# A change to a kernel

A Trainium2 kernel in raw Bass. Each change is traced through the code before it is run; then its result is given, and at the end why.

## The inputs

From the reference program:

~~~python
kernel_name = 'mk_adaln_ffn_d4_seqx_r8_b45e89'
~~~

The reference program's inputs, by name, type and shape:

~~~text
x: float32 [4, 256, 256]
fside_BxSxS_0: float32 [4, 256, 256]
cond_512: float32 [4, 64]
L0_cond_w: float32 [256]
L0_cond_u: float32 [256]
L0_ffn_gate_w: float32 [32, 256]
L0_ffn_gate_bias: float32 [32]
L0_ffn_fc1_w: float32 [128, 256]
L0_ffn_fc2_w: float32 [256, 128]
L0_ffn_w1: float32 [32, 128, 128]
L0_ffn_w2: float32 [32, 128, 128]
L0_ffn_shared_up_w: float32 [512, 256]
L0_ffn_shared_down_w: float32 [256, 512]
L1_cond_w: float32 [256]
L1_cond_u: float32 [256]
L1_ffn_W1: float32 [1024, 256]
L1_ffn_B1: float32 [1024]
L1_ffn_W2: float32 [256, 1024]
L1_ffn_B2: float32 [256]
L2_cond_w: float32 [256]
L2_cond_u: float32 [256]
L2_ffn_gate_weight: float32 [8, 256]
L2_ffn_gate_up_proj: float32 [8, 1024, 256]
L2_ffn_down_proj: float32 [8, 256, 512]
L3_cond_w: float32 [256]
L3_cond_u: float32 [256]
L3_ffn_w1: float32 [1024, 256]
L3_ffn_w2: float32 [1024, 256]
L3_ffn_w3: float32 [256, 1024]
~~~

## The kernel

This version passes the check below. Parts that the changes do not touch are left out, as marked.

~~~python
from contextlib import ExitStack
import concourse.bass as bass
from concourse import mybir
F32 = mybir.dt.float32
F32R = mybir.dt.float32r
BF16 = mybir.dt.bfloat16
I32 = mybir.dt.int32
ALU = mybir.AluOpType
ACT = mybir.ActivationFunctionType
AX = mybir.AxisListType
P = 128
B, S, C = 4, 256, 256
TOK = B * S
NT = TOK // P
KC = C // P
NBLK = B * KC
# ... lines 17 to 20 left out
EG = E0 // G0
SH = 512
HID = 1024
E2, I2 = 8, 512
TOP2 = 2
NB = (TOP2 * TOK + E2 * (P - 1)) // P
NBW = 24
RING = 3
ROUND = 12582912.0
Q = 127.0
ROUTED_SCALE = 2.5
# ... lines 32 to 38 stand in the diff
    with ExitStack() as ctx:
        sems = {}
        def sem(name):
            if name not in sems:
                sems[name] = ctx.enter_context(nc.semaphore(name))
            return sems[name]
        cursor = [-(-nc.sbuf_base // 32) * 32]
        def sb(name, shape, dt=F32):
            size = 2 if dt == BF16 else 4
            for n in shape[1:]:
                size *= n
            t = nc.alloc_sbuf_tensor_at(name, shape, dt, offset=cursor[0])
            cursor[0] += -(-size // 32) * 32
            return t
        ident = sb("ident", [P, P])
        x = sb("x", [P, NT, C])
        kT = sb("kT", [P, NBLK, S])
        ekk = sb("ekk", [P, NBLK, 2, S])
# ... lines 57 to 63 stand in the diff
        cThi = sb("cThi", [P, KC, TOK], F32R)
        cTlo = sb("cTlo", [P, KC, TOK], F32R)
# ... lines 66 to 68 left out
        euk3 = sb("euk3", [P, NBLK, S])
        assert cursor[0] <= after_turned
        cursor[0] = after_turned
        b1bc = sb("b1bc", [P, HID])
        b2bc = sb("b2bc", [P, C])
# ... lines 74 to 82 left out
        low8 = sb("low8", [P, E2, E2])
        cw0 = sb("cw0", [P, NT, E0])
        cw2 = sb("cw2", [P, NT, E2])
        st = sb("st", [P, 12, NT])
        pt = sb("pt", [P, 8, 2])
        ws = sb("ws", [P, 24])
        mk = sb("mk", [P, NT + 2, E2], BF16)
        below = sb("below", [P, P], BF16)
        every = sb("every", [P, P], BF16)
        lane = sb("lane", [P, P], BF16)
        slab = sb("slab", [P, NBW])
# ... lines 94 to 99 stand in the diff
        sm_raw = sb("sm_raw", [P, KC, E0 + LAT + SH])
        sm_hi = sb("sm_hi", [P, KC, E0 + LAT + SH], F32R)
        sm_lo = sb("sm_lo", [P, KC, E0 + LAT + SH], F32R)
        downw = sb("downw", [P, SH // P, C])
        fc2w = sb("fc2w", [P, C])
# ... lines 105 to 119 left out
        gu = sb("gu", [P, RING, KC, 2 * I2])
        dn = sb("dn", [P, RING, I2 // P, C])
        region2 = cursor[0]
        cursor[0] = region
        gy = sb("gy", [P, B, 2, 2, C])
# ... lines 125 to 130 left out
        slab_of = sb("slab_of", [P, 2 * NT, NBW], BF16)
        slab_val = sb("slab_val", [P, 2 * NT, 2 * NBW], BF16)
        r2c = sb("r2c", [P, 2, NT, E2 * E2])
# ... lines 134 to 137 left out
        qf = sb("qf", [P, 2, C])
        qT = sb("qT", [P, 2, KC, P], BF16)
        xp = sb("xp", [P, 2, HID])
        gl = sb("gl", [P, 3, HID])
        q2T = sb("q2T", [P, 2, HID // P, P], BF16)
        junk = sb("junk", [P, HID])
        cursor[0] = max(cursor[0], slot_end)
        xb = sb("xb", [P, RING, C])
        yb = sb("yb", [P, 2, C])
        rtraw = sb("rtraw", [P, KC, E2])
        lgs = sb("lgs", [P, NT, E2])
        r2 = sb("r2", [P, 10, NT, E2])
        slots = sb("slots", [P, 5, 2, NT])
        nblk = sb("nblk", [P, 6, E2])
        owner = sb("owner", [P, NBW, E2])
        owner_f = sb("owner_f", [P, 2, NBW])
        owner_i = sb("owner_i", [P, NBW], I32)
        row_f = sb("row_f", [P, 4, NBW])
        row_i = sb("row_i", [P, NBW], I32)
        dest_i = sb("dest_i", [P, NBW], I32)
# ... lines 158 to 161 left out
        q1raw = sb("q1raw", [P, KC, HID])
        q2raw = sb("q2raw", [P, HID // P, C])
        q1w = sb("q1w", [P, KC, HID], BF16)
        q2w = sb("q2w", [P, HID // P, C], BF16)
        cursor[0] = region3
        traw = sb("traw", [P, KC * HID])
        tw = sb("tw", [P, 3, KC * HID], BF16)
        assert max(cursor[0], region3 + 24 * 1024) <= nc.sbuf_usable_end
        bank = [ctx.enter_context(nc.psum_tensor(f"bank{i}", [P, 512], F32)) for i in range(8)]
        def one(ap, spec, **kw):
            return ap.rearrange(spec, **kw)
        DONE = [NBLK, 3 * NBLK, 3 * NBLK, 4 * NBLK]
# ... lines 174 to 178 left out
            return bank[(2, 3, 5, 6)[n % 4]]
        def cond2_bank(b):
# ... lines 181 to 186 stand in the diff
            return bank[(4, 7)[half]][:, 0:2 * P]
        def down_bank(v):
# ... lines 189 to 191 left out
        def _(sp):
            for b in range(B):
                sp.dma_start(kT[:, 2 * b:2 * b + 2, :], kt_d[:, 2 * b:2 * b + 2, :]).then_inc(sem(f"kT_in{b}"), 16)
                if b == 0:
                    for dst, src in ((te, te_d), (wl, w_d), (ul, u_d)):
                        sp.dma_start(dst[:], src).then_inc(sem("small_in"), 16)
                if b < 2:
                    sp.dma_start(x[:, TH * b:TH * b + TH, :], x_d[:, TH * b:TH * b + TH, :]).then_inc(sem(f"x_in{b}"), 16)
            sp.dma_start(sm_raw[:], sm_d).then_inc(sem("sm_in"), 16)
            sp.dma_start(gbias[:], gbias_d).then_inc(sem("l0_in"), 16)
            sp.dma_start(downw[:], down_d).then_inc(sem("l0_in"), 16)
            sp.dma_start(fc2w[:], fc2_d).then_inc(sem("l0_in"), 16)
            for dst, src in ((q1raw, q1_d), (q2raw, q2_d)):
                sp.dma_start(dst[:], src).then_inc(sem("q_in"), 16)
            for dst, src in ((b1bc, q1b_d), (b2bc, q2b_d)):
                sp.dma_start(dst[:], src).then_inc(sem("qb_in"), 16)
            def expert_weights(i, o):
                eg = 2 * i + o
                wait(sp, sem("w1_split"), eg - 1)
                sp.dma_start(w1raw[:, o, :], w1_d[:, eg, :]).then_inc(sem(f"w1_in{o}"), 16)
                wait(sp, sem("y_done"), 8 * eg - 8)
# ... lines 213 to 219 stand in the diff
            sp.dma_start(rtraw[:], rt_d).then_inc(sem("rt_in"), 16)
            for b in range(B):
                sp.wait_ge(sem("cond_ready"), 8 + b + 1)
                sp.dma_start(cond_d.rearrange("(t p) c -> p t c", p=P)[:, 2 * b:2 * b + 2, :],
                             cond[:, 2 * b:2 * b + 2, :]).then_inc(sem("cond_out"), 16)
            def ternary_in(m):
                if m == 0:
                    sp.wait_ge(sem("x2_ready"), NT)
                wait(sp, sem("t_quant"), m)
                sp.dma_start(traw[:], (t1_d, t2_d, t3_d)[m]).then_inc(sem("t_in"), 16)
            def block_weights(b):
                e = sp.value_load(owner_i[0:1, b:b + 1], min_val=0, max_val=E2 - 1)
                wait(sp, sem("up_done"), b - RING + 1)
                sp.dma_start(gu[:, b % RING, :, :], gu_d[bass.ds(e, 1), :, :, :].rearrange("o p k n -> p (o k) n")
                             ).then_inc(sem(f"gu_in{b % RING}"), 16)
                wait(sp, sem("d_done"), b - RING + 1)
                sp.dma_start(dn[:, b % RING, :, :], dn_d[bass.ds(e, 1), :, :, :].rearrange("o p k n -> p (o k) n")
# ... lines 237 to 242 stand in the diff
            sp.wait_ge(sem("y_out0"), 16 * ((NB + 1) // 2))
            sp.wait_ge(sem("y_out1"), 16 * (NB // 2))
            for b in range(B):
                for k in range(2):
                    rows_k = y_d[k * TOK + 2 * P * b:k * TOK + 2 * P * b + 2 * P, :]
                    sp.dma_start(gy[:, b, k, :, :], rows_k.rearrange("(t p) c -> p t c", p=P)).then_inc(sem(f"gy_in{b}"), 16)
            for t in range(NT):
                sp.wait_ge(sem("x4_ready"), t + 1)
                sp.dma_start(out_d[:, t, :], x[:, t, :]).then_inc(sem("out_done"), 16)
            sp.wait_ge(sem("out_done"), 16 * NT)
        @block.gpsimd
# ... lines 254 to 261 stand in the diff
            pool.memset(bw[:], 0.0).then_inc(sem("bw_zero"), 1)
# ... lines 263 to 268 stand in the diff
                               pattern=[[-1, P]], channel_multiplier=1).then_inc(sem("ident_ready"), 1)
            for low, n in ((low4, G0), (low8, E2)):
                pool.affine_select(out=low[:], in_=low[:], compare_op=ALU.is_gt, fill=0.0, base=0,
# ... lines 272 to 278 stand in the diff
                pool.iota(slab[:], [[1, NBW]], base=0, channel_multiplier=0, **kw).then_inc(sem("route_consts"), 1)
                pool.iota(edge[:], [[P, E2]], base=0, channel_multiplier=0, **kw).then_inc(sem("route_consts"), 1)
                pool.iota(tile_no[:], [[1, 2 * NT]], base=0, channel_multiplier=0, **kw).then_inc(sem("route_consts"), 1)
                pool.iota(spare[:], [[P, NBW]], base=2 * TOK + 1, channel_multiplier=1, **kw).then_inc(sem("route_consts"), 1)
                pool.iota(lane1[:], [[0, 1]], base=1, channel_multiplier=1, **kw).then_inc(sem("route_consts"), 1)
            def wkv_sums(n, blk, p):
                wait_alone("eu_ready", n + 1)
                pool.tensor_tensor(eu[:, p, 0, :], eu[:, p, 1, :], kT[:, blk, :], ALU.mult).then_inc(sem("euv_ready"), 1)
                for d, part in ((1, "den"), (0, "num")):
                    wait_alone("scan_" + part, n + 1)
                    pool.tensor_tensor(fw[:, p, d, :], fw[:, p, d, :], bw[:, p, d, :], ALU.add).then_inc(sem("both_" + part), 1)
# ... lines 290 to 293 left out
            for n in range(NBLK):
                wkv_sums(n, n, n % 2)
            route_consts()
            def split_w1(i, o):
                eg = 2 * i + o
                wait_alone(f"w1_in{o}", 16 * (i + 1))
                wait_alone("z_ready", 8 * eg - 8)
                pool.tensor_scalar(w1hi[:, o, :], w1raw[:, o, :], 1.0, 0.0, ALU.mult, ALU.add).then_inc(sem("w1_high"), 1)
                wait_alone("w1_high", eg + 1)
# ... lines 303 to 306 left out
            def expert_steps(i, last):
                for o in range(4):
                    q = 4 * i + o
# ... lines 310 to 320 stand in the diff
                                           ).then_inc(sem("q_round"), 1)
                    if last and o < 2:
                        pool.wait_ge(sem("q_round"), o + 1)
# ... lines 324 to 330 stand in the diff
                p = t % 2
                pool.wait_ge(sem(known), t // TH + 1)
                wait(pool, sem(free), t - 1)
                pool.tensor_scalar(qf[:, p, :], cond[:, t, :], scale[:, t:t + 1], ROUND, ALU.mult, ALU.add
# ... lines 335 to 338 left out
            for t in range(NT):
                if t + 3 < NT:
# ... lines 341 to 350 stand in the diff
            def gather_block(b):
                wait(pool, sem("xbt_ready"), b - RING + 1)
                pool.indirect_dma_start(xb[:, b % RING, :], None, cond_d,
                                        bass.IndirectOffsetOnAxis(ap=row_i[:, b:b + 1], axis=0)
                                        ).then_inc(sem(f"xb_in{b % RING}"), 16)
            def scatter_block(b):
                pool.wait_ge(sem("y_ready"), b + 1)
                pool.indirect_dma_start(y_d, bass.IndirectOffsetOnAxis(ap=dest_i[:, b:b + 1], axis=0), yb[:, b % 2, :], None
                                        ).then_inc(sem(f"y_out{b % 2}"), 16)
            def late_value(i):
                n = 3 * NBLK + i
# ... lines 362 to 364 left out
            def late_sum(i, d, part):
                n, p = 3 * NBLK + i, i % 2
                pool.wait_ge(sem("scan_" + part), n + 1)
                pool.tensor_tensor(fw[:, p, d, :], fw[:, p, d, :], bw[:, p, d, :], ALU.add).then_inc(sem("both_" + part), 1)
# ... lines 369 to 375 left out
            pool.wait_ge(sem("routed"), ROUTED["rows"])
            pool.wait_ge(sem("cond_out"), 16 * B)
            for b in range(RING):
                gather_block(b)
            for b in range(NB):
                if b + RING < NB:
                    gather_block(b + RING)
                if b == 2:
                    pool.wait_ge(sem("routed"), ROUTED["dest"])
                if b >= 2:
                    scatter_block(b - 2)
                if b < 2 * NBLK:
# ... lines 388 to 395 stand in the diff
            scatter_block(NB - 1)
# ... lines 397 to 418 left out
            for t in range(NT):
# ... lines 420 to 427 left out
                pool.tensor_tensor(st[:, 1, t:t + 1], st[:, 0, t:t + 1], ws[:, 23:24], ALU.mult).then_inc(sem("h3_scale"), 1)
        @block.scalar
        def _(act):
# ... lines 431 to 433 left out
            act.activation(wl[:], wl[:], ACT.Exp, scale=-1.0).then_inc(sem("wl_ready"), 1)
            act.wait_ge(sem("wl_ready"), 2)
            act.wait_ge(sem("te_sum"), 1)
            act.activation(tfb[:, 1, :], tfb[:, 0, :], ACT.Exp, scale=-1.0).then_inc(sem("te_exp"), 1)
# ... lines 438 to 442 left out
            def side_exp(b):
                act.wait_ge(sem("kmin_ready"), b + 1)
                act.activation(ekk[:, 2 * b:2 * b + 2, 1, :], ekk[:, 2 * b:2 * b + 2, 1, :], ACT.Exp).then_inc(sem("ek_ready"), 1)
# ... lines 446 to 510 left out
            def relu_scaled(q, i, o, j):
                eg = 2 * i + o // 2
                t = TH * (o % 2) + j
                wait(act, sem("h0_ready"), 4 * q + j - 1)
                wait(act, sem("z_ready"), 4 * q + j + 1)
# ... lines 516 to 522 stand in the diff
                wait(act, sem("t_ready"), 4 * q + e + 1)
                act.activation(hT[:, e % 2, :], bank[6 + e % 2][:], ACT.Copy).then_inc(sem("hT_ready"), 1)
            def latent_copy(s):
                act.wait_ge(sem("y_done"), 8 * EG - 4 + 4 * s)
# ... lines 527 to 532 left out
            def expert_steps(i, last):
                for o in range(4):
# ... lines 535 to 544 left out
                    wkv_exp(NBLK + q, o % 2)
# ... lines 546 to 548 left out
                    hT_copy(q, 3)
                    if more2:
# ... lines 551 to 557 stand in the diff
            def l1_first(t):
                p = t % 2
                act.wait_ge(sem("q1t_ready"), t + 1)
                wait(act, sem("m1_ready"), t - 1)
                act.activation(qT[:, p, :, :], bank[4][:, 0:C], ACT.Copy, bias=-ROUND).then_inc(sem("q1T_ready"), 1)
# ... lines 563 to 567 left out
            def l1_quant(t):
                p = t % 2
                act.wait_ge(sem("q2_scale"), t + 1)
                act.activation(gl[:, p, :], gl[:, p, :], ACT.Copy, bias=ROUND, scale=pt[:, 2, p:p + 1]
# ... lines 572 to 603 left out
            act.wait_ge(sem("kup3_ready"), NBLK)
            act.activation(euk3[:], euk3[:], ACT.Exp).then_inc(sem("euk3_ready"), 1)
            act.wait_ge(sem("routed"), ROUTED["lsub"])
# ... lines 607 to 609 left out
                act.wait_ge(sem("xbt_ready"), b + 1)
# ... lines 611 to 646 left out
            def l3_first(t):
# ... lines 648 to 650 left out
                act.activation(qT[:, p, :, :], bank[4][:, 0:C], ACT.Copy, bias=-ROUND).then_inc(sem("q1T3_ready"), 1)
# ... lines 652 to 659 left out
            def l3_square(t):
# ... lines 661 to 664 left out
                act.activation(junk[:], gl[:, t % 3, :], ACT.Square, scale=HID ** -0.5, accum_out=pt[:, 4, p:p + 1]
# ... lines 666 to 676 left out
        def _(dve):
            count = [0]
            def chain(ins):
                count[0] += 1
                ins.then_inc(sem("dve_step"), 1)
                dve.wait_ge(sem("dve_step"), count[0])
            dve.wait_ge(sem("small_in"), 48)
            dve.tensor_reduce(tfb[:, 0, :], te[:], AX.X, ALU.add).then_inc(sem("te_sum"), 1)
            def side_exp(b):
                dve.wait_ge(sem(f"kT_in{b}"), 16)
                dve.tensor_scalar(ekk[:, 2 * b:2 * b + 2, 1, :], kT[:, 2 * b:2 * b + 2, :], 30.0, None, ALU.min
# ... lines 688 to 696 left out
            dve.tensor_tensor(dec[:], wl[:].rearrange("p l (o k) -> p l o k", o=1).to_broadcast(lbk),
                              per_b[:, 2, :, :, :].to_broadcast(lbk), ALU.mult)
            dve.tensor_copy(ubk[:], ul[:].rearrange("p l (o k) -> p l o k", o=1).to_broadcast(lbk))
            chain(dve.tensor_copy(gain[:], per_b[:, 3, 0, :, :].to_broadcast([P, B, KC])))
            side_exp(1)
            decf = dec[:].rearrange("p l b k -> p (l b k)")
# ... lines 703 to 717 stand in the diff
                    wait(dve, sem("G_ready"), n - 1)
                if part % 2 == 0:
# ... lines 720 to 729 stand in the diff
                dve.tensor_scalar(fw[:, p, 1, :], fw[:, p, 1, :], 1e-8, None, ALU.max).then_inc(sem("den_ready"), 1)
            def gain_reciprocal(n, p):
                wait(dve, sem("den_ready"), n + 1)
                dve.reciprocal(fw[:, p, 1, :], fw[:, p, 1, :]).then_inc(sem("rden_ready"), 1)
            def gain_out(n, l, blk, p):
                wait(dve, sem("sum_num"), n + 1)
                wait(dve, sem("rden_ready"), n + 1)
                dve.scalar_tensor_tensor(out=GT[:, l % 2, blk, :], in0=fw[:, p, 0, :], scalar=col(gf, blk),
                                         in1=fw[:, p, 1, :], op0=ALU.mult, op1=ALU.mult).then_inc(sem("G_ready"), 1)
            def wkv_gain(n, l, blk, p):
                gain_max(n, p)
                gain_reciprocal(n, p)
                gain_out(n, l, blk, p)
# ... lines 743 to 856 left out
            dve.tensor_tensor(cw0[:], r(10).rearrange("p (t e) -> p t e", e=E0),
                              rt[:, 11, 2 * NT:3 * NT].rearrange("p (t o) -> p t o", o=1).to_broadcast([P, NT, E0]),
# ... lines 859 to 861 left out
            def weight_max(m):
                if m == 0:
                    dve.wait_ge(sem("q_in"), 32)
                dve.tensor_reduce(ws[:, m:m + 1], (q1raw, q2raw)[m][:].rearrange("p k n -> p (k n)"), AX.X, ALU.max,
                                  apply_absolute_value=True).then_inc(sem("wmax_part"), 1)
            def weight_scale():
                dve.wait_ge(sem("wmax_ready"), 1)
                chain(dve.reciprocal(ws[:, 4:6], ws[:, 2:4]))
                dve.tensor_scalar(ws[:, 6:8], ws[:, 4:6], Q, None, ALU.mult).then_inc(sem("wscale_ready"), 1)
                dve.wait_ge(sem("wscale_ready"), 1)
                chain(dve.tensor_scalar(ws[:, 4:6], ws[:, 2:4], 1.0 / (Q * Q), None, ALU.mult))
# ... lines 873 to 887 left out
            def expert_steps(i, last):
                for o in range(4):
                    q = 4 * i + o
                    n, l, blk, p = NBLK + q, 1 + o % 2, 2 * i + o // 2, o % 2
                    wkv_kup(n, l, blk, p)
                    for j in range(4):
# ... lines 894 to 897 left out
                        wkv_scan(n, l, blk, p, j)
# ... lines 899 to 910 stand in the diff
                t = slice(TH * s, TH * s + TH)
                dve.wait_ge(sem("cond_ready"), 6 + 2 * s)
                chain(dve.tensor_reduce(st[:, 0, t], cond[:, t, :], AX.X, ALU.max, apply_absolute_value=True))
                chain(dve.reciprocal(st[:, 1, t], st[:, 0, t]))
                dve.tensor_scalar(st[:, 2, t], st[:, 1, t], Q, None, ALU.mult).then_inc(sem("row_scale"), 1)
                chain(dve.tensor_scalar(st[:, 3, t], st[:, 0, t], ws[:, 4:5], None, ALU.mult))
# ... lines 917 to 925 left out
            def l1_scales(t):
# ... lines 927 to 929 left out
                chain(dve.tensor_reduce(pt[:, 0, p:p + 1], gl[:, p, :], AX.X, ALU.max, apply_absolute_value=True))
                chain(dve.reciprocal(pt[:, 1, p:p + 1], pt[:, 0, p:p + 1]))
                dve.tensor_scalar(pt[:, 3, p:p + 1], pt[:, 0, p:p + 1], ws[:, 5:6], None, ALU.mult)
                dve.tensor_scalar(pt[:, 2, p:p + 1], pt[:, 1, p:p + 1], Q, None, ALU.mult).then_inc(sem("q2_scale"), 1)
            def l1_out(t):
                dve.wait_ge(sem("m2_ready"), t + 1)
                dve.wait_ge(sem("xb_ready"), t + 1)
                dve.scalar_tensor_tensor(out=x[:, t, :], in0=bank[7][:, 0:C], scalar=pt[:, 3, t % 2:t % 2 + 1],
# ... lines 938 to 942 left out
            for t in range(-3, NT + 1):
# ... lines 944 to 956 left out
                if t == 2:
                    wkv_gain(3 * NBLK - 1, 2, NBLK - 1, 1)
# ... lines 959 to 965 left out
            for i in range(NBLK):
                dve.tensor_scalar(euk3[:, i, :], kT[:, i, :], col(ubf, 3 * NBLK + i), 30.0, ALU.add, ALU.min
                                  ).then_inc(sem("kup3_ready"), 1)
# ... lines 969 to 975 stand in the diff
            ranks(lgs[:], low8, E2, sq[0], sq[1], r2[:, 5, :, :])
            dve.tensor_scalar(mk[:, 1:NT + 1, :], r2[:, 5, :, :], float(TOP2), None, ALU.is_lt).then_inc(sem("routed"), 1)
            chain(dve.tensor_reduce(r2[:, 0, :, 0:1], lgs[:], AX.X, ALU.max))
            dve.tensor_tensor(r2[:, 1, :, :], lgs[:], per_token(0), ALU.subtract).then_inc(sem("routed"), 1)
            place = bank[6][:, 0:NT * E2].rearrange("p (t e) -> p t e", e=E2)
            total = bank[6][:, NT * E2:(NT + 1) * E2]
            dve.wait_ge(sem("routed"), ROUTED["mk"])
            dve.wait_ge(sem("summed"), SUMMED["place"])
            steps = r2c[:, 0, 0, :].rearrange("p (e j) -> p e j", j=E2)
            chain(dve.tensor_tensor(steps, total.rearrange("p (e o) -> p e o", o=1).to_broadcast([P, E2, E2]),
# ... lines 986 to 991 stand in the diff
            chain(dve.tensor_tensor(r2[:, 7, :, :], r2[:, 6, :, :], mk[:, 1:NT + 1, :], ALU.mult))
            dve.tensor_reduce(slots[:, 0, 1, :], r2[:, 7, :, :], AX.X, ALU.max)
            chain(dve.tensor_reduce(slots[:, 1, 0, :], r2[:, 7, :, :], AX.X, ALU.add))
# ... lines 995 to 997 left out
            chain(dve.scalar_tensor_tensor(out=slots[:, 4, :, :], in0=slots[:, 3, :, :], scalar=-float(P), in1=slots[:, 0, :, :],
# ... lines 999 to 1001 left out
            wide = [P, 2 * NT, NBW]
            chain(dve.tensor_tensor(slab_of[:], slab[:].rearrange("p (o j) -> p o j", o=1).to_broadcast(wide),
                                    slab_no.rearrange("p (i o) -> p i o", o=1).to_broadcast(wide), ALU.is_equal))
            dve.tensor_scalar(slab_val[:, :, 0:NBW], slab_of[:], lane1[:, 0:1], None, ALU.mult)
            dve.tensor_tensor(slab_val[:, :, NBW:2 * NBW], slab_of[:],
# ... lines 1007 to 1017 stand in the diff
                                           op0=ALU.mult, op1=ALU.add))
            chain(dve.tensor_scalar(row_f[:, 2, :], row_f[:, 1, :], float(TOK), -float(TOK), ALU.is_ge, ALU.mult))
            dve.scalar_tensor_tensor(out=row_i[:], in0=row_f[:, 1, :], scalar=0.0, in1=row_f[:, 2, :],
                                     op0=ALU.max, op1=ALU.add).then_inc(sem("routed"), 1)
            chain(dve.scalar_tensor_tensor(out=row_f[:, 3, :], in0=row_f[:, 1, :], scalar=0.0, in1=spare[:],
                                           op0=ALU.is_lt, op1=ALU.mult))
            dve.tensor_tensor(dest_i[:], row_f[:, 1, :], row_f[:, 3, :], ALU.add).then_inc(sem("routed"), 1)
            def softmax():
                dve.wait_ge(sem("lexp_ready"), 1)
                chain(dve.tensor_reduce(r2[:, 2, :, 0:1], r2[:, 1, :, :], AX.X, ALU.add))
                chain(dve.reciprocal(r2[:, 3, :, 0:1], r2[:, 2, :, 0:1]))
                chain(dve.tensor_tensor(r2[:, 4, :, :], r2[:, 1, :, :], per_token(3), ALU.mult))
            def top2_weights():
                chain(dve.tensor_tensor(r2[:, 6, :, :], mk[:, 1:NT + 1, :], r2[:, 4, :, :], ALU.mult))
                chain(dve.tensor_reduce(r2[:, 8, :, 0:1], r2[:, 6, :, :], AX.X, ALU.add))
                chain(dve.reciprocal(r2[:, 9, :, 0:1], r2[:, 8, :, 0:1]))
                chain(dve.tensor_tensor(cw2[:], r2[:, 6, :, :], per_token(9), ALU.mult))
                high = slots[:, 0, 1, :].rearrange("p (t o) -> p t o", o=1).to_broadcast([P, NT, E2])
# ... lines 1036 to 1039 left out
                dve.tensor_reduce(cw2p[:, 0, :], r2[:, 2, :, :], AX.X, ALU.add)
                chain(dve.tensor_reduce(cw2p[:, 1, :], r2[:, 3, :, :], AX.X, ALU.add))
            def ternary_sum(m):
                dve.wait_ge(sem("t_in"), 16 * m + 16)
# ... lines 1044 to 1050 stand in the diff
                dve.wait_ge(sem("t_round"), m + 1)
                dve.tensor_scalar(traw[:], traw[:], ROUND + 1.0, ROUND - 1.0, ALU.min, ALU.max).then_inc(sem("t_clipped"), 1)
# ... lines 1053 to 1057 left out
            def late_scan(i, part):
                n, p, d = 3 * NBLK + i, i % 2, 1 - part // 2
                if part == 0:
                    dve.wait_ge(sem("G_ready"), n - 1)
                if part % 2 == 0:
                    dve.tensor_tensor_scan(fw[:, p, d, :], col(decf, n).to_broadcast([P, S]), ekk[:, i, d, :], 0.0, ALU.mult, ALU.add)
                else:
                    dve.tensor_tensor_scan(bw[:, p, d, S - 2::-1], ekk[:, i, d, S - 1:0:-1], col(decf, n).to_broadcast([P, S - 1]),
                                           0.0, ALU.add, ALU.mult).then_inc(sem("scan_num" if part == 3 else "scan_den"), 1)
            for b in range(NB):
                if b < 2 * NBLK:
                    late_scan(b // 2, 2 * (b % 2))
                    late_scan(b // 2, 2 * (b % 2) + 1)
                if b >= 2 and b <= 2 * NBLK and b % 2 == 0:
                    gain_max(3 * NBLK + b // 2 - 1, (b // 2 - 1) % 2)
                block_h(b)
                if b >= 2 and b <= 2 * NBLK and b % 2 == 0:
                    gain_reciprocal(3 * NBLK + b // 2 - 1, (b // 2 - 1) % 2)
                    gain_out(3 * NBLK + b // 2 - 1, 3, b // 2 - 1, (b // 2 - 1) % 2)
                if b == 0:
                    softmax()
                if b == 1:
                    top2_weights()
                if b in (2, 8, 14):
                    ternary_sum((2, 8, 14).index(b))
                if b in (4, 10, 16):
                    ternary_round((4, 10, 16).index(b))
                if b in (5, 11, 17):
                    ternary_clip((5, 11, 17).index(b))
            def add_y(t):
                for k in range(2):
                    if k:
# ... lines 1090 to 1097 left out
            def rms_max(s):
                t = slice(TH * s, TH * s + TH)
                dve.wait_ge(sem("cond_ready"), 14 + 2 * s)
                dve.tensor_reduce(st[:, 6, t], cond[:, t, :], AX.X, ALU.max, apply_absolute_value=True
                                  ).then_inc(sem("c3_max"), 1)
            def rms_scales(s):
# ... lines 1104 to 1106 left out
                dve.tensor_scalar(st[:, 9, t], st[:, 7, t], ws[:, 21:22], None, ALU.mult)
                dve.tensor_scalar(st[:, 10, t], st[:, 7, t], ws[:, 22:23], None, ALU.mult)
# ... lines 1109 to 1114 left out
            chain(dve.tensor_scalar(ws[:, 21:24], ws[:, 15:18], 1.0 / Q, None, ALU.mult))
# ... lines 1116 to 1158 left out
        def _(pe):
# ... lines 1160 to 1257 left out
            def expert_y(q, i, o, e):
                slot = o // 2
# ... lines 1260 to 1267 stand in the diff
            pe.wait_ge(sem("xl_low"), 2)
            for j in range(4):
# ... lines 1270 to 1297 left out
            def latent_out(s):
                if s == 0:
                    pe.wait_ge(sem("l0_in"), 48)
                    pe.wait_ge(sem("h0_ready"), 4 * 2 * EG)
                pe.wait_ge(sem("ylat_ready"), s + 1)
                for v in range(2 * s, 2 * s + 2):
                    for half in range(2):
                        t = 2 * (v % 2) + half
                        ins = pe.matmul(bank[v if v < 2 else 4 + v][:, half * C:half * C + C],
# ... lines 1307 to 1313 stand in the diff
            turn_gain(1, 2)
            pe.wait_ge(sem("x1_ready"), 3)
# ... lines 1316 to 1344 left out
            def second(t, tag, out_ready, weight):
                wait(pe, sem(out_ready), t)
                for c in range(8):
                    if c % 4 == 0:
                        pe.wait_ge(sem("q2T_ready" + tag), 2 * t + c // 4 + 1)
                    ins = pe.matmul(bank[7][:, 0:C], q2T[:, t % 2, c, :], weight(c), start=(c == 0), stop=(c == 7))
# ... lines 1351 to 1378 left out
            def logits(b):
                pe.wait_ge(sem("cT2_ready"), b + 1)
                for t in (2 * b, 2 * b + 1):
                    for k in range(KC):
                        ins = pe.matmul(bank[5][:, t * E2:t * E2 + E2], cT2[:, k, t * P:t * P + P], rtraw[:, k, :],
# ... lines 1384 to 1391 left out
            logits(1)
            turn_cond2(2)
# ... lines 1394 to 1400 stand in the diff
            for j in range(NT, 0, -1):
                ins = pe.matmul(bank[6][:, (j - 1) * E2:(NT + 1) * E2], every[:], marks[:, 0:(NT + 2 - j) * E2],
                                start=False, stop=(j == 1), skip_group_check=(j > 1))
            ins.then_inc(sem("summed"), 1)
            for i in range(2 * NT):
                pe.wait_ge(sem("lane_ready"), i + 1)
                if i == 0:
# ... lines 1408 to 1416 stand in the diff
            def gate_up(b):
                pe.wait_ge(sem("xbT_ready"), b + 1)
                pe.wait_ge(sem(f"gu_in{b % RING}"), 16 * (b // RING + 1))
                wait(pe, sem("hm_ready"), b - 1)
                for up in range(2):
                    for k in range(KC):
                        ins = pe.matmul(bank[2 * (b % 2) + up][:], xbT[:, b % 2, k, :], gu[:, b % RING, k, up * I2:up * I2 + I2],
                                        start=(k == 0), stop=(k == KC - 1))
                    ins.then_inc(sem("up_done" if up else "gate_done"), 1)
# ... lines 1426 to 1433 left out
            def block_down(b):
                pe.wait_ge(sem(f"dn_in{b % RING}"), 16 * (b // RING + 1))
                wait(pe, sem("y_ready"), b)
                for j in range(4):
                    if j % 2 == 0:
                        pe.wait_ge(sem("hT2_ready"), 2 * b + j // 2 + 1)
                    ins = pe.matmul(y_bank(b), hT2[:, b % 2, j, :], dn[:, b % RING, j, :], start=(j == 0), stop=(j == 3))
# ... lines 1441 to 1454 left out
            w_first = [lambda k, m=m, h=h: tw[:, m, HID * k + 512 * h:HID * k + 512 * h + 512]
                       for h in range(2) for m in range(2)]
            turn_rows(0, "3", "q13_ready")
            for t in range(-2, NT):
# ... lines 1459 to 1466 left out
                if t >= 0:
                    second(t, "3", "x4_ready", lambda c: tw[:, 2, C * c:C * c + C])
# ... lines 1469 to 1518 left out
~~~

## The check

Each version is built for the chip and then run in the instruction-level simulator with its race detector on. The run must end, and the outputs must be finite and agree with the reference within bounds. A version can fail by a data race, a semaphore race, a deadlock, NaN or inf, wrong values, a read of memory that it has not written, or a refusal by the build. The simulator fills memory that was never written with NaN and refuses most reads of bytes that still belong to an earlier tile.

## Change 1, to the kernel above

~~~diff
--- before.py
+++ after.py
@@ -32,7 +32,7 @@
 ROUTED = {"mk": 1, "lsub": 2, "owner": 3, "rows": 4, "dest": 5}
 SUMMED = {"logit": 1, "place": 2, "rows": 3}
 def wait(eng, sem, value):
-    if not isinstance(value, int) or value > 0:
+    if value > 0:
         eng.wait_ge(sem, value)
 def build(nc, x_d, kt_d, te_d, w_d, u_d, sm_d, gbias_d, down_d, fc2_d, w1_d, w2_d,
           q1_d, q1b_d, q2_d, q2b_d, rt_d, gu_d, dn_d, t1_d, t2_d, t3_d, cond_d, y_d, out_d):
@@ -57,7 +57,6 @@
         GT = sb("GT", [P, 2, NBLK, S])
         eu = sb("eu", [P, 2, 2, S])
         fw = sb("fw", [P, 2, 2, S])
-        ekb = sb("ekb", [P, 2, 2, S])
         bw = sb("bw", [P, 2, 2, S])
         cond = sb("cond", [P, NT, C])
         turned = cursor[0]
@@ -94,6 +93,7 @@
         edge = sb("edge", [P, E2])
         tile_no = sb("tile_no", [P, 2 * NT])
         ones8 = sb("ones8", [P, E2])
+        ones = sb("ones", [P, P])
         lane1 = sb("lane1", [P, 1])
         spare = sb("spare", [P, NBW])
         region = cursor[0]
@@ -181,6 +181,8 @@
             return bank[(4, 0, 1, 2)[b]]
         def xb_bank(b):
             return bank[5][:, 0:C]
+        def total_bank():
+            return bank[5][:, C:C + 1]
         def y_bank(b):
             return bank[6][:, 0:C]
         def hidden_bank(half):
@@ -213,7 +215,7 @@
                 sp.dma_start(w2raw[:, o, :, :], w2_d[:, eg, :, :]).then_inc(sem(f"w2_in{o}"), 16)
             expert_weights(0, 0)
             expert_weights(0, 1)
-            with sp.Fori(1, EG // 2) as i:
+            for i in range(1, EG // 2):
                 expert_weights(i, 0)
                 expert_weights(i, 1)
             sp.wait_ge(sem("x1_ready"), 4)
@@ -237,6 +239,8 @@
                              ).then_inc(sem(f"dn_in{b % RING}"), 16)
             sp.wait_ge(sem("routed"), ROUTED["owner"])
             for b in range(NB):
+                if 0 < b < RING:
+                    sp.wait_ge(sem(f"xb_in{b - 1}"), 16)
                 block_weights(b)
                 if b in (1, 8, 14):
                     ternary_in((1, 8, 14).index(b))
@@ -254,8 +258,6 @@
         def _(pool):
             def wait_alone(name, value):
                 wait(pool, sem(name), value)
-                if not isinstance(value, int):
-                    pool.sem_inc(sem("pool_waited"), 1)
             pool.memset(ident[:], 0.0).then_inc(sem("consts"), 1)
             pool.memset(low4[:], 1.0).then_inc(sem("consts"), 1)
             pool.memset(low8[:], 1.0).then_inc(sem("consts"), 1)
@@ -263,6 +265,7 @@
             pool.memset(below[:], 1.0).then_inc(sem("route_consts"), 1)
             pool.memset(every[:], 1.0).then_inc(sem("route_consts"), 1)
             pool.memset(ones8[:], 1.0).then_inc(sem("route_consts"), 1)
+            pool.memset(ones[:], 1.0).then_inc(sem("route_consts"), 1)
             pool.memset(mk[:], 0.0).then_inc(sem("route_consts"), 1)
             pool.wait_ge(sem("consts"), 3)
             pool.affine_select(out=ident[:], in_=ident[:], compare_op=ALU.not_equal, fill=1.0, base=0,
@@ -272,7 +275,7 @@
                                    pattern=[[1, n], [-1, n]], channel_multiplier=0).then_inc(sem("low_ready"), 1)
             def route_consts():
                 kw = dict(allow_small_or_imprecise_dtypes=True)
-                pool.wait_ge(sem("route_consts"), 4)
+                pool.wait_ge(sem("route_consts"), 5)
                 pool.affine_select(out=below[:], in_=below[:], compare_op=ALU.is_gt, fill=0.0, base=0,
                                    pattern=[[1, P]], channel_multiplier=-1).then_inc(sem("route_consts"), 1)
                 pool.iota(lane[:], [[1, P]], base=0, channel_multiplier=0, **kw).then_inc(sem("route_consts"), 1)
@@ -310,11 +313,11 @@
                     if o % 2 and not last:
                         split_w1(i + 1, o // 2)
                     wkv_sums(NBLK + q, 2 * i + o // 2, o % 2)
-                    if isinstance(i, int) and i == 0 and o == 1:
+                    if i == 0 and o == 1:
                         pool.wait_ge(sem("wmax_part"), 2)
                         pool.partition_all_reduce(ws[:, 2:4], ws[:, 0:2], P, bass.bass_isa.ReduceOp.max
                                                   ).then_inc(sem("wmax_ready"), 1)
-                    if isinstance(i, int) and i == 0 and o >= 2:
+                    if i == 0 and o >= 2:
                         raw = (q1raw, q2raw)[o - 2]
                         pool.wait_ge(sem("wscale_ready"), 1)
                         pool.tensor_scalar(raw[:], raw[:], ws[:, 4 + o:5 + o], ROUND, ALU.mult, ALU.add
@@ -324,7 +327,7 @@
                         pool.tensor_scalar((q1w, q2w)[o][:], (q1raw, q2raw)[o][:], -ROUND, 1.0, ALU.add, ALU.mult
                                            ).then_inc(sem("q_quant"), 1)
             expert_steps(0, False)
-            with pool.Fori(1, EG // 2 - 1) as i:
+            for i in range(1, EG // 2 - 1):
                 expert_steps(i, False)
             expert_steps(EG // 2 - 1, True)
             def quant_rows(t, scale, known, ready, free):
@@ -341,10 +344,6 @@
                     quant_rows(t + 3, st[:, 2, :], "row_scale", "q1_ready", "q1t_ready")
                 pool.wait_ge(sem("sig_ready"), 2 + t // TH + 1)
                 pool.tensor_tensor(x[:, t, :], x[:, t, :], b2bc[:], ALU.add).then_inc(sem("xb_ready"), 1)
-            def ternary_total(m):
-                pool.wait_ge(sem("tsum_part"), m + 1)
-                pool.partition_all_reduce(ws[:, 12 + m:13 + m], ws[:, 9 + m:10 + m], P,
-                                          bass.bass_isa.ReduceOp.add).then_inc(sem("tsum_ready"), 1)
             def ternary_write(m):
                 pool.wait_ge(sem("t_clipped"), m + 1)
                 pool.tensor_scalar(tw[:, m, :], traw[:], -ROUND, 1.0, ALU.add, ALU.mult).then_inc(sem("t_quant"), 1)
@@ -388,8 +387,6 @@
                     late_sum(b // 2, 1 - b % 2, ("den", "num")[b % 2])
                     if b % 2 and b // 2 + 1 < NBLK:
                         late_value(b // 2 + 1)
-                if b in (3, 9, 15):
-                    ternary_total((3, 9, 15).index(b))
                 if b in (6, 12, 18):
                     ternary_write((6, 12, 18).index(b))
             scatter_block(NB - 2)
@@ -516,7 +513,7 @@
                 act.wait_ge(sem("cw0_ready"), 1)
                 for e in range(4):
                     ins = act.activation(rl[:, j % 2, e * P:e * P + P], bank[j][:, e * P:e * P + P], ACT.Relu,
-                                         scale=cw0[:, t, bass.ds(4 * eg + e, 1)])
+                                         scale=cw0[:, t, 4 * eg + e:4 * eg + e + 1])
                 ins.then_inc(sem("r_ready"), 1)
             def hT_copy(q, e):
                 wait(act, sem("y_done"), 4 * q + e - 1)
@@ -551,7 +548,7 @@
                         relu_scaled(q + 2, i, o + 2, 0)
                         relu_scaled(q + 2, i, o + 2, 1)
             expert_steps(0, False)
-            with act.Fori(1, EG // 2 - 1) as i:
+            for i in range(1, EG // 2 - 1):
                 expert_steps(i, False)
             expert_steps(EG // 2 - 1, True)
             latent_copy(1)
@@ -703,15 +700,11 @@
             ubf = ubk[:].rearrange("p l b k -> p (l b k)")
             gf = gain[:].rearrange("p b k -> p (b k)")
             def col(ap, i):
-                return ap[:, i:i + 1] if isinstance(i, int) else ap[:, bass.ds(i, 1)]
-            def early(n):
-                return isinstance(n, int) and n < NBLK
+                return ap[:, i:i + 1]
             def wkv_kup(n, l, blk, p):
                 wait(dve, sem("sum_num"), n - 1)
                 dve.tensor_scalar(eu[:, p, 1, :], kT[:, blk, :], col(ubf, NBLK * l + blk), 30.0, ALU.add, ALU.min
                                   ).then_inc(sem("kup_ready"), 1)
-                if not early(n):
-                    dve.tensor_copy(ekb[:, p, :, :], ekk[:, blk, :, :]).then_inc(sem("ekb_ready"), 1)
             def wkv_scan(n, l, blk, p, part):
                 d = 1 - part // 2
                 if part == 0:
@@ -720,10 +713,7 @@
                     dve.tensor_tensor_scan(fw[:, p, d, :], col(decf, NBLK * l + blk).to_broadcast([P, S]),
                                            ekk[:, blk, d, :], 0.0, ALU.mult, ALU.add)
                 else:
-                    if not early(n):
-                        wait(dve, sem("ekb_ready"), n - NBLK + 1)
-                    back = ekk[:, blk, d, S - 1:0:-1] if early(n) else ekb[:, p, d, S - 1:0:-1]
-                    dve.tensor_tensor_scan(bw[:, p, d, S - 2::-1], back, col(decf, NBLK * l + blk).to_broadcast([P, S - 1]),
+                    dve.tensor_tensor_scan(bw[:, p, d, S - 2::-1], ekk[:, blk, d, S - 1:0:-1], col(decf, NBLK * l + blk).to_broadcast([P, S - 1]),
                                            0.0, ALU.add, ALU.mult).then_inc(sem("scan_num" if part == 3 else "scan_den"), 1)
             def gain_max(n, p):
                 wait(dve, sem("sum_den"), n + 1)
@@ -899,12 +889,12 @@
                         if last and o == 3 and j == 2:
                             add_routed(0)
                             add_routed(1)
-                        if j == 2 and not (o == 0 and isinstance(i, int) and i == 0):
+                        if j == 2 and not (o == 0 and i == 0):
                             wkv_gain(n - 1, 1 + (o - 1) % 2, 2 * i + (o - 1) // 2, 1 - p)
-                    if isinstance(i, int) and i == 0:
+                    if i == 0:
                         (lambda: weight_max(0), lambda: weight_max(1), weight_scale, lambda: None)[o]()
             expert_steps(0, False)
-            with dve.Fori(1, EG // 2 - 1) as i:
+            for i in range(1, EG // 2 - 1):
                 expert_steps(i, False)
             expert_steps(EG // 2 - 1, True)
             def row_scales(s):
@@ -969,7 +959,7 @@
             lg = bank[5][:, 0:NT * E2].rearrange("p (t e) -> p t e", e=E2)
             def per_token(i):
                 return r2[:, i, :, 0:1].to_broadcast([P, NT, E2])
-            dve.wait_ge(sem("route_consts"), 11)
+            dve.wait_ge(sem("route_consts"), 12)
             dve.wait_ge(sem("summed"), SUMMED["logit"])
             chain(dve.tensor_copy(lgs[:], lg))
             sq = [r2c[:, i, :, :].rearrange("p t (g h) -> p t g h", g=E2) for i in range(2)]
@@ -986,6 +976,11 @@
                                     edge[:].rearrange("p (o j) -> p o j", o=1).to_broadcast([P, E2, E2]), ALU.is_gt))
             chain(dve.tensor_reduce(nblk[:, 0, :], steps, AX.X, ALU.add))
             chain(dve.tensor_tensor_scan(nblk[:, 1, :], ones8[:], nblk[:, 0, :], 0.0, ALU.mult, ALU.add))
+            wide = [P, NBW, E2]
+            chain(dve.tensor_tensor(owner[:], slab[:].rearrange("p (j o) -> p j o", o=1).to_broadcast(wide),
+                                    nblk[:, 1, :].rearrange("p (o e) -> p o e", o=1).to_broadcast(wide), ALU.is_ge))
+            chain(dve.tensor_reduce(owner_f[:, 0, :], owner[:], AX.X, ALU.add))
+            dve.tensor_scalar(owner_i[:], owner_f[:, 0, :], float(E2 - 1), None, ALU.min).then_inc(sem("routed"), 1)
             chain(dve.tensor_tensor(nblk[:, 2, :], nblk[:, 1, :], nblk[:, 0, :], ALU.subtract))
             chain(dve.scalar_tensor_tensor(out=r2[:, 6, :, :], in0=nblk[:, 2, :].rearrange("p (o e) -> p o e", o=1).to_broadcast([P, NT, E2]),
                                            scalar=float(P), in1=place, op0=ALU.mult, op1=ALU.add))
@@ -1007,11 +1002,6 @@
                               tile_no[:].rearrange("p (i o) -> p i o", o=1).to_broadcast(wide), ALU.mult)
             for i in range(2 * NT):
                 dve.tensor_scalar(lane_of[:, i, :], lane[:], lane_no[:, i:i + 1], None, ALU.is_equal).then_inc(sem("lane_ready"), 1)
-            wide = [P, NBW, E2]
-            chain(dve.tensor_tensor(owner[:], slab[:].rearrange("p (j o) -> p j o", o=1).to_broadcast(wide),
-                                    nblk[:, 1, :].rearrange("p (o e) -> p o e", o=1).to_broadcast(wide), ALU.is_ge))
-            chain(dve.tensor_reduce(owner_f[:, 0, :], owner[:], AX.X, ALU.add))
-            dve.tensor_scalar(owner_i[:], owner_f[:, 0, :], float(E2 - 1), None, ALU.min).then_inc(sem("routed"), 1)
             dve.wait_ge(sem("summed"), SUMMED["rows"])
             chain(dve.tensor_scalar(row_f[:, 0, :], bank[7][:, 0:NBW], -1.0, None, ALU.add))
             chain(dve.scalar_tensor_tensor(out=row_f[:, 1, :], in0=bank[7][:, NBW:2 * NBW], scalar=float(P), in1=row_f[:, 0, :],
@@ -1044,7 +1034,9 @@
                 dve.tensor_reduce(ws[:, 9 + m:10 + m], traw[:], AX.X, ALU.add, apply_absolute_value=True).then_inc(sem("tsum_part"), 1)
             def ternary_round(m):
                 dve.wait_ge(sem("tsum_ready"), m + 1)
-                chain(dve.tensor_scalar(ws[:, 15 + m:16 + m], ws[:, 12 + m:13 + m], 1.0 / (C * HID), 1e-5, ALU.mult, ALU.max))
+                dve.tensor_scalar(ws[:, 15 + m:16 + m], total_bank(), 1.0 / (C * HID), 1e-5, ALU.mult, ALU.max
+                                  ).then_inc(sem("tsum_read"), 1)
+                dve.wait_ge(sem("tsum_read"), m + 1)
                 chain(dve.reciprocal(ws[:, 18 + m:19 + m], ws[:, 15 + m:16 + m]))
                 dve.tensor_scalar(traw[:], traw[:], ws[:, 18 + m:19 + m], ROUND, ALU.mult, ALU.add).then_inc(sem("t_round"), 1)
             def ternary_clip(m):
@@ -1260,8 +1252,8 @@
                 if o % 2 == 0 and e == 0:
                     pe.wait_ge(sem(f"w2_in{slot}"), 16 * (i + 1))
                 wait(pe, sem("hT_ready"), 4 * q + e + 1)
-                start = isinstance(i, int) and i == 0 and o < 2 and e == 0
-                stop = isinstance(i, int) and i == EG // 2 - 1 and o >= 2 and e == 3
+                start = i == 0 and o < 2 and e == 0
+                stop = i == EG // 2 - 1 and o >= 2 and e == 3
                 pe.matmul(bank[4 + o % 2][:], w2raw[:, slot, e, :], hT[:, e % 2, :], start=start, stop=stop,
                           skip_group_check=True).then_inc(sem("y_done"), 1)
             pe.wait_ge(sem("sh_ready"), 8)
@@ -1307,7 +1299,7 @@
                                         ylat[:, s, t * P:t * P + P], fc2w[:], start=True, stop=True)
                     ins.then_inc(sem("fo_ready"), 1)
             expert_steps(0, False)
-            with pe.Fori(1, EG // 2 - 1) as i:
+            for i in range(1, EG // 2 - 1):
                 expert_steps(i, False)
             expert_steps(EG // 2 - 1, True)
             latent_out(1)
@@ -1394,7 +1386,7 @@
             logits(2)
             turn_cond2(3)
             logits(3).then_inc(sem("summed"), 1)
-            pe.wait_ge(sem("route_consts"), 11)
+            pe.wait_ge(sem("route_consts"), 12)
             pe.wait_ge(sem("routed"), ROUTED["mk"])
             marks = mk[:].rearrange("p t e -> p (t e)")
             pe.matmul(bank[6][:, 0:(NT + 1) * E2], below[:], marks[:, E2:(NT + 2) * E2], start=True, stop=False)
@@ -1408,9 +1400,16 @@
                     pe.wait_ge(sem("x2_ready"), NT)
                 ins = pe.matmul(bank[7][:, 0:2 * NBW], lane_of[:, i, :], slab_val[:, i, :], start=(i == 0), stop=(i == 2 * NT - 1))
             ins.then_inc(sem("summed"), 1)
+            def ternary_total(m):
+                pe.wait_ge(sem("tsum_part"), m + 1)
+                pe.matmul(total_bank(), ones[:], ws[:, 9 + m:10 + m], start=True, stop=True).then_inc(sem("tsum_ready"), 1)
             def turn_block(b):
                 pe.wait_ge(sem(f"xb_in{b % RING}"), 16 * (b // RING + 1))
                 wait(pe, sem("xbT_ready"), b)
+                if b in (5, 11, 17):
+                    ternary_total((5, 11, 17).index(b))
+                if b in (6, 12, 18):
+                    pe.wait_ge(sem("tsum_read"), (6, 12, 18).index(b) + 1)
                 for k in range(KC):
                     ins = pe.transpose(xb_bank(b)[:, k * P:k * P + P], xb[:, b % RING, k * P:k * P + P], ident[:])
                 ins.then_inc(sem("xbt_ready"), 1)
~~~

### Trace

1. Hunks in order.
   - `wait` loses its register test.
   - `ekb` goes (2·2·256·4 = 4096 bytes) and `ones` [P, P] fp32 comes (512 bytes).
   - `total_bank()` names `bank[5][:, C:C + 1]`.
   - The five `Fori` loops become Python loops.
   - SP waits on `xb_in{b - 1}` for b = 1, 2.
   - Pool loses `pool_waited`, gains one memset, and loses its `ternary_total`.
   - ACT's scale uses a static slice.
   - DVE loses `early` and the `ekb` copy, and the backward scan reads `ekk`.
   - `route_consts` waits go from 11 to 12 and 4 to 5.
   - The `owner` block moves earlier.
   - `ternary_round` reads `total_bank()` and increments `tsum_read`.
   - PE gains `ternary_total` at blocks 5, 11, 17 and a `tsum_read` wait at 6, 12, 18.

2. Unrolling. `expert_steps(0)`, `range(1, EG // 2 - 1)` and `EG // 2 - 1` cover every i once, as before. SP covers 1 to EG // 2 − 1. The `i == 0` conditions now test plain integers: i = 1 gives false, as `isinstance(i, int)` did for a register. `start = i == 0 and o < 2 and e == 0` is true only for the first trips into banks 4 and 5, and `stop` only on the last trip. `4 * eg + e:4 * eg + e + 1` is one column, the same as `bass.ds(..., 1)`. The trip logic is equal.

3. Backward scan without `ekb`. Could `ekk[:, blk, d, S - 1:0:-1]` be unready or overwritten? The early pass reads the same eight blocks on the same engine, and `late_scan` still reads `ekk` in the third layer, so the data must survive. The removed `ekb_ready` wait protected only the copy. For `bw` reuse, `wait(dve, sem("G_ready"), n - 1)` at part 0 stands: at n = 10 it needs 9, so gain 8, the previous user of the same p, is complete, and that gain needed both Pool sums. No new writer of `ekk` appears in the printed lines.

4. Count of `route_consts`. Memsets: `below`, `every`, `ones8`, `ones`, `mk` = 5, matching `wait_ge(..., 5)`. Then `below` select, `lane`, `slab`, `edge`, `tile_no`, `spare`, `lane1` = 7. The total is 12, matching DVE and PE. `ones` is therefore written before PE passes its wait of 12, well ahead of block 5.

5. Moved `owner`. The inputs `slab` (wait 12) and `nblk[:, 1, :]` (chained scan) are ready. The `routed` order is mk 1, lsub 2, owner 3, rows 4, dest 5, matching `ROUTED`. `wide` is set to `[P, NBW, E2]`, then reassigned to `[P, 2 * NT, NBW]` before `slab_of`. The names hold.

6. SP's new wait. At b = 1 SP needs `xb_in0` ≥ 16, from gather 0, which needs rows (4) and `cond_out` at 64. All `cond_out` DMAs are issued by SP earlier in its program, and the rows path (lanes, PE matmuls, DVE) needs no block weights in the printed lines. Can gather 3 also supply counts to `xb_in0`? It waits `xbt_ready` ≥ 1, which PE gives after seeing `xb_in0` ≥ 16, so only gather 0 can reach 16. There is neither a cycle nor a shared wait.

7. Operand legality of the total. `pe.matmul(total_bank(), ones[:], ws[:, 9 + m:10 + m], start=True, stop=True)`: stationary [128, 128] fp32, moving [128, 1] fp32, output [128, 1] fp32 at byte 1024 of bank 5, inside one bank. Every output partition gets the sum over the 128 partitions, as the all-reduce did. `ws` column 9 + m is ordered by `tsum_part` ≥ m + 1. `tensor_scalar` takes one PSUM tensor, and `chain` and the `tsum_read` wait cover its output before `reciprocal` reads it.

8. Progress. DVE at b = 2 posts `tsum_part` 1. PE's turn 5 needs it, along with gather 5, which Pool issues at its b = 2 after `xbt_ready` ≥ 3. DVE at b = 4 waits `tsum_ready` 1, from turn 5. Turn 6 waits `tsum_read` 1. A cycle would need PE to put turn 6 before `gate_up(4)`, or turn 5 behind DVE's block 5. The PE block loop is left out. For m = 2 the trips are sum 14, turn 17, round 16, with NB = 3064 // 128 = 23, so all three fire.

9. Bank 5 after the total. Who touches it while DVE reads column 256? At b = 5 PE runs, in order: the total matmul with `.then_inc(sem("tsum_ready"), 1)`, then, with no wait between, `pe.transpose(xb_bank(b)[:, k * P:k * P + P], ...)` for k = 0, 1, into `bank[5][:, 0:C]`. DVE's `dve.wait_ge(sem("tsum_ready"), m + 1)` opens on the matmul's completion, and DVE then reads `bank[5][:, 256:257]`. The only wait that could hold PE, `pe.wait_ge(sem("tsum_read"), ...)`, stands in turns 6, 12 and 18, after block 5's transposes. So DVE's read and two PE writes to bank 5, on all four quadrants, are unordered.

10. Does the disjoint range save it? Columns 0 to 255 and 256 share one 2 KiB bank. The Trainium skill's PSUM page says that a TensorE write and a VectorE read in one bank and quadrant at the same time raise a collision error even when their columns are disjoint, and that guards must be by bank. The bytes never overlap, so a purely byte-wise view would close this; a bank view does not.

11. Second pairing. After `xbt_ready` 6, ACT copies block 5 out of bank 5 to feed `xbT_ready`. Nothing orders that read against DVE's read of column 256 either; the same page counts read against read as a collision. The preceding side is closed: `wait(pe, sem("xbT_ready"), b)` precedes the total, so block 4's copy is finished when PE writes.

12. Numbers are otherwise right. The transposes never write column 256 and clearing written-bits leaves data, so DVE would get the right total. The next total at turn 11 follows turn 6's `tsum_read` wait. Space falls by about 3.5 KiB.

13. Weighing. Everything but bank 5 closes, leaving the unseen PE order. The forecast is a PSUM bank conflict at block 5: `tsum_ready` releases DVE while the block's transposes go into the same bank, and the `tsum_read` wait comes one block late. The doubt is whether accesses to disjoint columns are flagged.

Verdict before the run: it fails with a data race (chance of passing: 36 in 100).

### Result

The version failed with a data race.

~~~text
PsumBankConflict: PSUM bank conflict (core 0): DVE READ(bank5) and the earlier PE WRITE(bank5) both use PSUM bank 5, partitions 0-31, and nothing orders them: the earlier instruction is PE instruction #990 and engine DVE is only synchronized with PE instructions through #988.
Prior Instruction I-5604 :  PE Matmult out=[dt.float32@bank5_set+128:[[512, 128], [1, 128]]] in=[dt.float32@ident_49_set:[[128, 128], [1, 128]], dt.float32@xb_125_set+640:[[768, 128], [1, 128]]] start_tensor_calc=True stop_tensor_calc=True is_transpose=True tile_size=(128, 128) tile_position=(0, 0)  update:S[xbt_ready]++1
Current Instruction I-3833 : DVE TensorScalarPtr wait:S[tsum_ready]>=1 out=[dt.float32@ws_78_set+15:[[24, 128], [1, 1]]] in=[dt.float32@bank5_set+256:[[512, 128], [1, 1]], 0.000003814697265625, 0.00001] op0=AluOpType.mult reverse0=False op1=AluOpType.max reverse1=False apply_transpose=False is_tensor_scalar_addr=False is_scalar_tensor_tensor=False is_tensor_tensor_scan=False negate_second_output=False  update:S[tsum_read]++1
~~~

## Trying a fix

Step 9 found this fault: PE #990 is block 5's second transpose (`xb` offset 640), and DVE's `tsum_ready` wait covers only through #988. ACT should read column 256 before finishing block 5's copy; this also closes step 11's pairing without making PE wait for DVE.

~~~diff
--- before.py
+++ after.py
@@ -606,4 +606,7 @@
             def block_turned(b):
                 act.wait_ge(sem("xbt_ready"), b + 1)
+                if b in (5, 11, 17):
+                    m = (5, 11, 17).index(b)
+                    act.activation(ws[:, 12 + m:13 + m], total_bank(), ACT.Copy).then_inc(sem("tsum_ready"), 1)
                 wait(act, sem("up_done"), b - 1)
                 act.activation(xbT[:, b % 2, :, :], xb_bank(b), ACT.Copy).then_inc(sem("xbT_ready"), 1)
@@ -1035,7 +1038,5 @@
             def ternary_round(m):
                 dve.wait_ge(sem("tsum_ready"), m + 1)
-                dve.tensor_scalar(ws[:, 15 + m:16 + m], total_bank(), 1.0 / (C * HID), 1e-5, ALU.mult, ALU.max
-                                  ).then_inc(sem("tsum_read"), 1)
-                dve.wait_ge(sem("tsum_read"), m + 1)
+                chain(dve.tensor_scalar(ws[:, 15 + m:16 + m], ws[:, 12 + m:13 + m], 1.0 / (C * HID), 1e-5, ALU.mult, ALU.max))
                 chain(dve.reciprocal(ws[:, 18 + m:19 + m], ws[:, 15 + m:16 + m]))
                 dve.tensor_scalar(traw[:], traw[:], ws[:, 18 + m:19 + m], ROUND, ALU.mult, ALU.add).then_inc(sem("t_round"), 1)
@@ -1403,5 +1404,5 @@
             def ternary_total(m):
                 pe.wait_ge(sem("tsum_part"), m + 1)
-                pe.matmul(total_bank(), ones[:], ws[:, 9 + m:10 + m], start=True, stop=True).then_inc(sem("tsum_ready"), 1)
+                pe.matmul(total_bank(), ones[:], ws[:, 9 + m:10 + m], start=True, stop=True)
             def turn_block(b):
                 pe.wait_ge(sem(f"xb_in{b % RING}"), 16 * (b // RING + 1))
@@ -1409,6 +1410,4 @@
                 if b in (5, 11, 17):
                     ternary_total((5, 11, 17).index(b))
-                if b in (6, 12, 18):
-                    pe.wait_ge(sem("tsum_read"), (6, 12, 18).index(b) + 1)
                 for k in range(KC):
                     ins = pe.transpose(xb_bank(b)[:, k * P:k * P + P], xb[:, b % RING, k * P:k * P + P], ident[:])
~~~

ACT reads after `xbt_ready` 6, and turn 6 waits for `xbT_ready` 6; DVE now reads `ws`, so it never touches bank 5 here. `ws` columns 12 to 14 are free, and `tsum_ready` still counts three. The risk is left-out ACT order: its block 5 copy must not follow work that needs DVE beyond block 4. `gate_up(5)` needs that copy, so a cycle is unlikely. Chance of passing: 85 in 100.

The patched version passed the check.

The passing run confirms the repair: ACT now makes both reads of bank 5 after `xbt_ready` reports the block's transposes done and before `xbT_ready` frees the bank, so this cures the fault (the patched version was not run on a chip). That ACT's order allowed this was a guess at left-out lines, which the run bears out. It gives up DVE's direct PSUM read and the `tsum_read` handshake and adds an ACT copy; the matmul total stays. No other printed place needs the same mending.

## Why change 1 failed

The Trainium skill's PSUM page makes guarding go by bank and quadrant, not by address. Before the change no total lay in bank 5: Pool's `partition_all_reduce` left it in `ws`, and the block's transposes and copy took turns through `xbt_ready` and `xbT_ready`. The change added a reader outside that handshake.

By that page an overlap on a chip raises `PSUM_COLLISION`, and a colliding read mostly gets wrong data; this version was not run on a chip. The right total of step 12 therefore holds only where the accesses do not meet.

The trace in hindsight. The forecast was right. Steps 9 and 10 decided it. The doubt in step 13 about disjoint columns is settled: the check flags them.

Step 3 is false in one detail: "`late_scan` still reads `ekk` in the third layer". It uses `3 * NBLK + i`, and the `gain_out` call in the same block loop has layer index 3, the fourth. Step 7 is also false in one detail: `chain` no longer wraps that `tensor_scalar`, so the `tsum_read` wait alone covers its output before `reciprocal` reads it.

Step 8 rested on the left-out PE loop; the message shows that DVE's first read was reached. Step 11, the ACT copy, rested on left-out lines and no message names it; in the patched version ACT reads the total as well, so that pair of engines is gone.

To carry over. When a small PSUM result is put in spare columns of a bank in use, check that the read is ordered against every access by another engine to any column of that bank in the same quadrants, reads included. Either the writer waits for the reader before its next write there, or the reader waits until those writes are done, as in the patch; a wait one trip later leaves the writes in between unordered.
